# Quantised FFN, lookup-table FFN, selective scan and routed experts

A Trainium2 kernel in Tile, and a series of changes to it. Each change is traced through the code, then its result is given.

The kernel takes four batches of 512 tokens through a smoothed quantised gated FFN, an FFN whose weights are looked up in a table, a selective scan and a layer of 32 routed experts. Each stage is a Python generator. `staggered` starts the batches of `smooth_quant` at fixed distances, and `weave` interleaves whole streams by weight until every one is exhausted, so these two fix the written order. TensorE transposes and multiplies into PSUM banks shared by tag, VectorE and ScalarE evacuate and scale, GpSimd does some elementwise work and the scatters, and most loads are issued from the sync queue. Semaphores and slots are assigned by the scheduler from the data dependencies, the tags and their `bufs`; `clear` additionally holds its zeroing DMAs with `keep_in_program_order`.

## The inputs

The reference program's inputs, by name, type and shape:

~~~text
x: float32 [4, 512, 512]
fside_BxS2xS2_0: float32 [4, 512, 512]
ctx_1024: float32 [4, 512, 256]
L0_ffn_lut: float32 [16]
L0_ffn_gate_idx: int32 [1376, 512]
L0_ffn_up_idx: int32 [1376, 512]
L0_ffn_down_idx: int32 [512, 1376]
L1_xattn_in_proj_w: float32 [512, 256]
L1_xattn_conv_w: float32 [512, 1, 4]
L1_xattn_conv_b: float32 [512]
L1_xattn_x_proj_w: float32 [48, 512]
L1_xattn_dt_proj_w: float32 [512, 16]
L1_xattn_dt_proj_b: float32 [512]
L1_xattn_A_log: float32 [512, 16]
L1_xattn_D: float32 [512]
L1_ffn_gate_w: float32 [512, 32]
L1_ffn_w_gate: float32 [32, 512, 192]
L1_ffn_w_up: float32 [32, 512, 192]
L1_ffn_w_down: float32 [32, 192, 512]
~~~

## The kernel

This version passes the check below. Parts that the changes do not touch are left out, as marked.

~~~python
from contextlib import ExitStack
from itertools import chain, islice
import concourse.bass as bass
import concourse.tile as tile
from concourse import mybir
from concourse._compat import with_exitstack
from concourse.masks import make_identity, make_upper_triangular
F32 = mybir.dt.float32
BF16 = mybir.dt.bfloat16
F16 = mybir.dt.float16
I32 = mybir.dt.int32
U32 = mybir.dt.uint32
AF = mybir.ActivationFunctionType
ALU = mybir.AluOpType
AX = mybir.AxisListType
PSUM = bass.MemoryType.PSUM
DRAM = bass.MemoryType.DRAM
P = 128
NB = 4
S = 512
HID = 512
NT = NB * S // P
TPB = S // P
KH = HID // P
DC = 256
INTER = 1376
NLUT = 16
NIC = -(-INTER // P)
NST = 16
CPT = P // NST
RANK = 16
NE = 32
TOPK = 8
EI = 192
CAP = 2 * (NB * S * TOPK // NE)
SLOTS = 576
EARLY = 8
ROOM = (320, 320)
LAST = 2
LO = 32
ROW = HID + NE
LN_EPS = 1e-5
Q_EPS = 1e-6
QMAX = 127.0
MAGIC = 12582912.0
class Kernel:
    def __init__(self, tc, t):
        self.tc, self.nc, self.t = tc, tc.nc, t
    def constants(self, ctx):
        nc, tc = self.nc, self.tc
        self.const = ctx.enter_context(tc.tile_pool(name="const", bufs=1))
        self.small = ctx.enter_context(tc.tile_pool(name="small", bufs=2))
        self.dram = ctx.enter_context(tc.tile_pool(name="dram", bufs=1, space=DRAM))
        c = self.const
        self.ident = c.tile([P, P], F32, name="ident")
        make_identity(nc, self.ident)
        self.identb = c.tile([P, P], BF16, name="identb")
        nc.vector.tensor_copy(self.identb, self.ident)
        self.magic = c.tile([P, 1], F32, name="magic")
        nc.vector.memset(self.magic, MAGIC)
        self.unmagic = c.tile([P, 1], F32, name="unmagic")
        nc.vector.memset(self.unmagic, -MAGIC)
        self.half = c.tile([P, 4], F32, name="half")
        nc.vector.memset(self.half, 0.5)
        self.mhalf = c.tile([P, 4], F32, name="mhalf")
        nc.vector.memset(self.mhalf, -0.5)
        self.x = c.tile([P, NT, HID], F32, name="x")
    def banks(self, ctx, **bufs):
        self.bufs = bufs
        self.ps = ctx.enter_context(self.tc.tile_pool(name="ps", bufs=2, space=PSUM))
    def bank(self, tag, name, dtype=F32):
        return self.ps.tile([P, 512], dtype, tag=tag, name=name, bufs=self.bufs[tag])
    def ln_stats(self, src, n):
        nc = self.nc
        st = self.small.tile([P, n, 6], F32, tag="ln_st", name="ln_st")
        mv = self.small.tile([P, n, 2], F32, tag="ln_mv", name="ln_mv")
        rs = self.small.tile([P, n], F32, tag="ln_rs", name="ln_rs")
        for i in range(n):
            nc.vector.bn_stats(st[:, i, :], src[:, i, :])
            nc.vector.bn_aggr(mv[:, i, :], st[:, i, :])
        off = self.small.tile([P, n], F32, tag="ln_off", name="ln_off")
# ... lines 82 to 85 left out
        return rs, off
    def normalize(self, dst, src, stats, i):
        rs, off = stats
        self.nc.scalar.activation(dst, src, AF.Identity, bias=off[:, i : i + 1], scale=rs[:, i : i + 1])
    def layernorm(self, dst, src, n):
        stats = self.ln_stats(src, n)
        for i in range(n):
            self.normalize(dst[:, i, :], src[:, i, :], stats, i)
    def column_absmax(self, rows, n, width, name):
        nc = self.nc
        am = self.small.tile([P, KH], F32, tag=f"am_{name}", name=f"am_{name}")
        for k in range(width // P):
            pt = self.bank("t", "pt_am")
            for i in range(n):
                nc.tensor.transpose(pt[:, i * P : (i + 1) * P], rows[:, i, k * P : (k + 1) * P], self.ident)
            nc.vector.tensor_reduce(am[:, k : k + 1], pt[:, : n * P], AX.X, ALU.max, apply_absolute_value=True)
        return am
    def smoothing(self, am_x, am_w, nk):
        nc = self.nc
        s = self.small.tile([P, KH], F32, tag="s", name="s")
        inv = self.small.tile([P, KH], F32, tag="inv_s", name="inv_s")
        nc.vector.tensor_scalar(inv[:, :nk], am_w[:, :nk], Q_EPS, None, ALU.max)
        nc.vector.reciprocal(inv[:, :nk], inv[:, :nk])
        nc.vector.scalar_tensor_tensor(s[:, :nk], am_x[:, :nk], Q_EPS, inv[:, :nk], ALU.max, ALU.mult)
        nc.gpsimd.tensor_tensor(s[:, :nk], s[:, :nk], self.half[:, :nk], ALU.pow)
        nc.vector.tensor_scalar(s[:, :nk], s[:, :nk], Q_EPS, None, ALU.max)
        nc.vector.reciprocal(inv[:, :nk], s[:, :nk])
        return s, inv
    def along_free(self, col, nk, name):
        pt = self.bank("t", f"pt_{name}")
        for k in range(nk):
            self.nc.tensor.matmul(
                pt[:, k * P : (k + 1) * P],
                lhsT=col[:, k : k + 1].to_broadcast([P, P]),
                rhs=self.ident,
                start=True,
                stop=True,
            )
        return pt
    def quantize(self, pool, rows, n, width, col, name):
# ... lines 126 to 131 left out
        sc = self.small.tile([P, TPB], F32, tag=f"sc_{name}", name=f"sc_{name}")
        iv = self.small.tile([P, TPB], F32, tag="iv", name="iv")
# ... lines 134 to 141 left out
        q = pool.tile([P, n, width], BF16, tag="q", name=f"q_{name}")
        nc.scalar.activation(q, rows, AF.Identity, bias=self.unmagic)
        yield
        qT = pool.tile([P, nk, n * P], BF16, tag=f"qT_{name}", name=f"qT_{name}", bufs=1)
# ... lines 146 to 152 left out
    def scales_row(self, pool, sc, name):
        row = pool.tile([P, TPB * P], F32, tag="sc_row", name=f"row_{name}", bufs=1)
        self.nc.scalar.copy(row, self.along_free(sc, TPB, name))
        return row
    def smooth_quant(self, ap, b):
        nc, t = self.nc, self.t
        xb = self.x[:, b * TPB : (b + 1) * TPB, :]
        nc.sync.dma_start(out=xb, in_=t["x"][b].rearrange("(i p) d -> p i d", p=P))
        w = ap.tile([P, TPB, HID], F32, tag="w", name="w")
        nc.sync.dma_start(out=w, in_=t["fside"][b].rearrange("(i p) d -> p i d", p=P))
        dw = ap.tile([P, TPB, DC], F32, tag="dw", name="dw")
        nc.sync.dma_start(out=dw, in_=t["ctx"][b].rearrange("(i p) d -> p i d", p=P))
        yield
        xn = ap.tile([P, TPB, HID], F32, tag="xn", name="xn")
        self.layernorm(xn, xb, TPB)
        yield
        am_x = self.column_absmax(xn, TPB, HID, "x")
        yield
        am_w = self.column_absmax(w, TPB, HID, "w")
        yield
        am_d = self.column_absmax(dw, TPB, DC, "d")
        s, inv = self.smoothing(am_x, am_w, KH)
        yield
        xT, x_sc = yield from self.quantize(ap, xn, TPB, HID, inv, "x")
        wT, w_sc = yield from self.quantize(ap, w, TPB, HID, s, "w")
        w_row = self.scales_row(ap, w_sc, "w")
        a = ap.tile([P, TPB, DC], F32, tag="a", name="a")
        for i in range(TPB):
            ph = self.bank("m", "ph")
            for k in range(KH):
                nc.tensor.matmul(
                    ph, lhsT=xT[:, k, i * P : (i + 1) * P], rhs=wT[:, k, :], start=k == 0, stop=k == KH - 1
                )
            h = ap.tile([P, HID], F32, tag="h", name="h")
            nc.vector.scalar_tensor_tensor(h, ph, x_sc[:, i : i + 1], w_row, ALU.mult, ALU.mult)
            nc.scalar.activation(a[:, i, :], h[:, :DC], AF.Silu)
            nc.vector.tensor_tensor(a[:, i, :], a[:, i, :], h[:, DC:], ALU.mult)
            yield
        am_a = self.column_absmax(a, TPB, DC, "a")
        s, inv = self.smoothing(am_a, am_d, DC // P)
        yield
        aT, a_sc = yield from self.quantize(ap, a, TPB, DC, inv, "a")
        dT, d_sc = yield from self.quantize(ap, dw, TPB, DC, s, "d")
        d_row = self.scales_row(ap, d_sc, "d")
        for i in range(TPB):
            po = self.bank("m", "po")
            for k in range(DC // P):
                nc.tensor.matmul(
                    po, lhsT=aT[:, k, i * P : (i + 1) * P], rhs=dT[:, k, :], start=k == 0, stop=k == DC // P - 1
                )
            o = ap.tile([P, HID], F32, tag="h", name="o")
            nc.vector.scalar_tensor_tensor(o, po, a_sc[:, i : i + 1], d_row, ALU.mult, ALU.mult)
            nc.gpsimd.tensor_tensor(xb[:, i, :], xb[:, i, :], o, ALU.add)
            yield
    def lut_tables(self, c, wp):
        nc, t = self.nc, self.t
        self.wg = wp.tile([P, KH, INTER], F32, name="wg")
        self.wu = wp.tile([P, KH, INTER], F32, name="wu")
        self.wd = wp.tile([P, NIC, HID], F32, name="wd")
        all_ = c.tile([P, NLUT], F32, name="lut_all")
        nc.sync.dma_start(out=all_, in_=t["lut"].unsqueeze(0).partition_broadcast(P).rearrange("p o k -> p (o k)"))
        pi = c.tile([P, 2], I32, name="lut_pi")
        nc.gpsimd.iota(pi, pattern=[[0, 2]], base=0, channel_multiplier=1)
        nc.vector.tensor_scalar(pi[:, 0:1], pi[:, 0:1], 3, None, ALU.bitwise_and)
        nc.vector.tensor_scalar(pi[:, 1:2], pi[:, 1:2], 2, None, ALU.logical_shift_right)
        pf = c.tile([P, 2], F32, name="lut_pf")
        nc.vector.tensor_copy(pf, pi)
        lut = c.tile([P, 4], F32, name="lut")
        own = c.tile([P, 4], F32, name="lut_own")
        for v in range(4):
            nc.vector.tensor_scalar(own[:, v : v + 1], pf[:, 0:1], float(v), None, ALU.is_equal)
            entries = all_.rearrange("p (g v) -> p v g", v=4)[:, v, :]
            if v:
                nc.vector.scalar_tensor_tensor(lut, entries, own[:, v : v + 1], lut, ALU.mult, ALU.add)
            else:
                nc.vector.tensor_scalar(lut, entries, own[:, v : v + 1], None, ALU.mult)
        self.lut_v = c.tile([P, 4], F32, name="lut_v")
        for g in range(4):
            nc.vector.tensor_scalar(self.lut_v[:, g : g + 1], pf[:, 0:1], 4.0 * g, None, ALU.add)
        ci = c.tile([P, 32], I32, name="lut_ci")
        nc.gpsimd.iota(ci, pattern=[[1, 32]], base=0, channel_multiplier=0)
        cf = c.tile([P, 32], F32, name="lut_cf")
        nc.vector.tensor_copy(cf, ci)
        part = c.tile([P, 4], BF16, name="lut_part")
        parts = c.tile([P, 3, 4], F32, name="lut_parts")
        self.lut_t = c.tile([P, 3, 4, 32], BF16, name="lut_t")
        for j in range(3):
            nc.vector.tensor_copy(part, lut)
            nc.vector.tensor_copy(parts[:, j, :], part)
            nc.vector.tensor_tensor(lut, lut, parts[:, j, :], ALU.subtract)
            for g in range(4):
                nc.vector.tensor_scalar(
                    self.lut_t[:, j, g, :], cf, pf[:, 1:2], parts[:, j, g : g + 1], ALU.is_equal, ALU.mult
                )
        jobs = []
        for a in (0, INTER // 2):
            for dst, name in ((self.wg, "gate_idx"), (self.wu, "up_idx")):
                for k in range(KH):
                    jobs.append((dst[:, k, :], name, k * P, P, a, INTER // 2, INTER // 4))
        for k in range(NIC):
            rows = min(P, INTER - k * P)
            jobs.append((self.wd[:rows, k, :], "down_idx", k * P, rows, 0, HID, HID))
        self.jobs = jobs
    def lut_indices(self, jobs):
        for i, job in enumerate(jobs):
            _, name, r0, rows, a, n, _ = job
            sc = self.dram.tile([32, rows // 32, n], BF16, name=f"idx_b{i}")
            self.nc.gpsimd.dma_start(
                out=sc, in_=self.t[name][r0 : r0 + rows, a : a + n].rearrange("(c s) n -> s c n", s=32)
            )
            yield sc, job
    def lut_weights(self, pool, jobs):
        nc = self.nc
        jobs = self.lut_indices(jobs)
        ready = list(islice(jobs, 5))
        while ready:
            sc, (dst, _, _, rows, a, n, step) = ready.pop(0)
            ready.extend(islice(jobs, 1))
            ncol = rows // 32
            ix = pool.tile([P, 4 * INTER // 2], BF16, tag="ix", name="ix")
            nc.sync.dma_start(
                out=ix[:, : ncol * n],
                in_=sc.rearrange("r c n -> r (c n)").unsqueeze(1).to_broadcast([32, 4, ncol * n]),
            )
            pt = [self.bank("yd"[i], f"pw{i}") for i in range(n // step)]
            for g in range(4):
                oh = pool.tile([P, 4 * INTER // 2], BF16, tag="oh", name="oh")
                nc.vector.tensor_scalar(
                    oh[:, : ncol * n], ix[:, : ncol * n], self.lut_v[:, g : g + 1], None, ALU.is_equal
                )
                for i in range(n // step):
                    for j in range(3):
                        for c in range(ncol):
                            nc.tensor.matmul(
                                pt[i][32 * c : 32 * c + 32, :step],
                                lhsT=self.lut_t[:, j, g, :],
                                rhs=oh[:, c * n + i * step : c * n + (i + 1) * step],
                                start=g == 0 and j == 0,
                                stop=g == 3 and j == 2,
                            )
                if g == 3:
                    for i in range(n // step):
                        nc.scalar.copy(dst[:, a + i * step : a + (i + 1) * step], pt[i][:rows, :step])
                yield
    def lut_ffn(self, bp, b):
        nc = self.nc
        W = 2 * P
        for hb in range(TPB // 2):
            xb = self.x[:, b * TPB + 2 * hb : b * TPB + 2 * hb + 2, :]
            xT = bp.tile([P, KH, W], F32, tag="xT", name="xT", bufs=1)
            stats = self.ln_stats(xb, 2)
            for i in range(2):
                xn = bp.tile([P, 1, HID], F32, tag="xn", name="xn", bufs=1)
                self.normalize(xn[:, 0, :], xb[:, i, :], stats, i)
                pt = self.bank("t", "pt_x")
                for k in range(KH):
# ... lines 309 to 311 left out
            h = bp.tile([P, NIC, W], F32, tag="h", name="h", bufs=1)
            for c in range(NIC):
                m = min(P, INTER - c * P)
                pg = self.bank("m", "pgu")
                for j, w in enumerate((self.wg, self.wu)):
                    for k in range(KH):
                        nc.tensor.matmul(
# ... lines 319 to 324 left out
                g = bp.tile([P, W], F32, tag="g", name="g")
# ... lines 326 to 329 left out
            for i in range(2):
                po = self.bank("t", "po_f")
                for c in range(NIC):
# ... lines 333 to 339 left out
                    )
                nc.vector.tensor_tensor(xb[:, i, :], xb[:, i, :], po, ALU.add)
                yield
    def scan_weights(self, mp):
        nc, t = self.nc, self.t
        self.in_w = mp.tile([P, DC // P, HID], F32, name="in_w", bufs=1)
        nc.sync.dma_start(out=self.in_w, in_=t["in_w"].rearrange("(k p) e -> p k e", p=P))
        self.xp_w = mp.tile([P, KH, RANK + 2 * NST], F32, name="xp_w", bufs=1)
        nc.sync.dma_start(out=self.xp_w, in_=t["xp_w"].rearrange("(k p) e -> p k e", p=P))
        self.dt_w = mp.tile([RANK, HID], F32, name="dt_w", bufs=1)
        nc.sync.dma_start(out=self.dt_w, in_=t["dt_w"])
        self.conv_w = mp.tile([P, KH, 4], F32, name="conv_w", bufs=1)
        nc.sync.dma_start(out=self.conv_w, in_=t["conv_w"])
        self.vecs = mp.tile([P, 3, KH], F32, name="vecs", bufs=1)
        for i, v in enumerate(("conv_b", "dt_b", "D")):
            nc.sync.dma_start(out=self.vecs[:, i, :], in_=t[v])
        nc.vector.tensor_scalar(self.conv_w, self.conv_w, 0.5, None, ALU.mult)
        nc.vector.tensor_scalar(self.vecs[:, 0, :], self.vecs[:, 0, :], 0.5, None, ALU.mult)
        self.xdbl = self.dram.tile([NB, 3, NST, S], F32, name="xdbl")
        self.dts = self.dram.tile([NB, HID, 2, S], F32, name="dts")
        self.u = [None] * NB
    def tile_rows(self, wp, c):
        nc, t = self.nc, self.t
        def tl(shape, dtype, name, bufs=1):
            return c.tile(shape, dtype, tag=f"rows_{name}", name=name, bufs=bufs)
        def numbers(n, pattern):
            i = tl([P, n], I32, "num_i")
            nc.gpsimd.iota(i, pattern=pattern, base=0, channel_multiplier=0)
            f = tl([P, n], F32, "num_f")
            nc.vector.tensor_copy(f, i)
            return f
        pi = tl([P, 2], I32, "row_i")
        nc.gpsimd.iota(pi, pattern=[[0, 2]], base=0, channel_multiplier=1)
        nc.vector.tensor_scalar(pi[:, 0:1], pi[:, 0:1], CPT - 1, None, ALU.bitwise_and)
        nc.vector.tensor_scalar(pi[:, 1:2], pi[:, 1:2], 3, None, ALU.logical_shift_right)
        pf = tl([P, 2], F32, "row_f")
        nc.vector.tensor_copy(pf, pi)
        self.sum_states = wp.tile([P, 4, 32], F32, name="sum_states")
        nc.vector.tensor_scalar(
            self.sum_states.rearrange("p v m -> p (v m)"),
            numbers(P, [[-CPT, 4], [1, 32]]),
            pf[:, 0:1],
            None,
            ALU.is_equal,
        )
        log = tl([P, KH, NST], F32, "A_log")
        nc.sync.dma_start(out=log, in_=t["A_log"])
        own = tl([P, P], F32, "A_own")
        nc.vector.tensor_scalar(own, numbers(P, [[0, NST], [1, CPT]]), pf[:, 0:1], None, ALU.is_equal)
        place = tl([P, NST], F32, "A_place")
        nc.vector.tensor_scalar(place, numbers(NST, [[1, 4], [4, 4]]), pf[:, 1:2], None, ALU.is_equal)
        pa = self.bank("d", "pa")
        for e in range(KH):
            spread = tl([P, NST, CPT], F32, "A_spread")
            nc.vector.tensor_tensor(
                spread,
                own.rearrange("p (n c) -> p n c", c=CPT),
                log[:, e, :].unsqueeze(2).to_broadcast([P, NST, CPT]),
                ALU.mult,
            )
            nc.tensor.matmul(
                pa[:, e * NST : (e + 1) * NST],
                lhsT=spread.rearrange("p n c -> p (n c)"),
                rhs=place,
                start=True,
                stop=True,
            )
        self.A = wp.tile([P, KH * NST], F32, name="A")
        nc.scalar.activation(self.A, pa[:, : KH * NST], AF.Exp)
        nc.vector.tensor_scalar(self.A, self.A, -1.0, None, ALU.mult)
    def prepare(self, mp, up, b):
        nc, t = self.nc, self.t
        conv_b, dt_b, _ = (self.vecs[:, i, :] for i in range(3))
        cT = mp.tile([P, DC // P, S], F32, tag="c", name="cT", bufs=1)
        nc.sync.dma_start(out=cT, in_=t["ctxT"][b].rearrange("(k p) l -> p k l", p=P))
        u = self.u[b] = up.tile([P, KH, S], F32, tag="u", name="u", bufs=1)
        for e in range(KH):
            pi = self.bank(self.prep_tag, "pi")
            for k in range(DC // P):
                nc.tensor.matmul(
                    pi, lhsT=self.in_w[:, k, e * P : (e + 1) * P], rhs=cT[:, k, :], start=k == 0, stop=k == DC // P - 1
                )
            acc = mp.tile([P, S], F32, tag="acc", name="acc", bufs=1)
            nc.scalar.activation(
                acc, pi, AF.Identity, bias=conv_b[:, e : e + 1], scale=self.conv_w[:, e, 3:4]
            )
            for j in (2, 1, 0):
                a = 3 - j
                nc.vector.scalar_tensor_tensor(
                    acc[:, a:], pi[:, : S - a], self.conv_w[:, e, j : j + 1], acc[:, a:], ALU.mult, ALU.add
                )
            nc.scalar.activation(u[:, e, :], acc, AF.Tanh)
            nc.vector.scalar_tensor_tensor(u[:, e, :], u[:, e, :], 1.0, acc, ALU.add, ALU.mult)
            yield
        px = self.bank(self.prep_tag, "px")
        nx = RANK + 2 * NST
        for e in range(KH):
            nc.tensor.matmul(px[:nx, :], lhsT=self.xp_w[:, e, :], rhs=u[:, e, :], start=e == 0, stop=e == KH - 1)
        xd = mp.tile([P, DC // P, S], F32, tag="c", name="xd", bufs=1)[:nx, 0, :]
        nc.scalar.copy(xd, px[:nx, :])
        nc.scalar.dma_start(out=self.xdbl[b].rearrange("g n l -> (g n) l"), in_=xd)
        yield
        for e in range(KH):
            pd = self.bank(self.prep_tag, "pd")
            nc.tensor.matmul(
                pd, lhsT=self.dt_w[:, e * P : (e + 1) * P], rhs=xd[:RANK, :], start=True, stop=True
            )
            d = mp.tile([P, 2, S], F32, tag="dt", name="dt", bufs=2)
            dt, w = d[:, 0, :], d[:, 1, :]
            nc.scalar.activation(w, pd, AF.Abs, bias=dt_b[:, e : e + 1])
            nc.scalar.activation(dt, pd, AF.Relu, bias=dt_b[:, e : e + 1])
            nc.scalar.activation(w, w, AF.Exp, scale=-1.0)
            lost = mp.tile([P, S], F32, tag="acc", name="lost", bufs=1)
            nc.vector.tensor_scalar(lost, w, 1.0, -1.0, ALU.add, ALU.add)
            nc.gpsimd.tensor_tensor(lost, w, lost, ALU.subtract)
            nc.scalar.activation(w, w, AF.Ln, bias=1.0)
            nc.gpsimd.tensor_tensor(dt, dt, lost, ALU.add)
            nc.gpsimd.tensor_tensor(dt, dt, w, ALU.add)
            nc.gpsimd.tensor_tensor(w, dt, u[:, e, :], ALU.mult)
            nc.gpsimd.dma_start(out=self.dts[b, e * P : (e + 1) * P], in_=d)
            yield
    def scan(self, mp, b):
# ... lines 462 to 464 left out
        BC = mp.tile([P, 2, S], F32, tag="BC", name="BC", bufs=1)
        for g in range(2):
            nc.sync.dma_start(
                out=BC[:, g, :], in_=self.xdbl[b, 1 + g].unsqueeze(1).to_broadcast([NST, CPT, S])
            )
        for e in range(KH):
            py = self.bank("y", f"py{e}")
            for v in range(4):
                scs = []
                for j in range(4):
                    r0 = e * P + 32 * j + CPT * v
                    d = mp.tile([P, 2, S], F32, tag="d", name="d", bufs=4)
                    nc.sync.dma_start(
                        out=d, in_=self.dts[b, r0 : r0 + CPT].unsqueeze(0).to_broadcast([NST, CPT, 2, S])
                    )
# ... lines 480 to 482 left out
                    dBu = mp.tile([P, S], F32, tag="dBu", name="dBu", bufs=3)
                    product = nc.gpsimd.tensor_tensor(dBu, d[:, 1, :], BC[:, 0, :], ALU.mult)
                    sc = mp.tile([P, S], F32, tag="sc", name="sc", bufs=5)
                    if j == 0:
                        nc.vector.tensor_tensor_scan(sc, st, dBu, 0.0, ALU.mult, ALU.add)
                    else:
                        nc.vector.tensor_tensor_scan(st, st, dBu, 0.0, ALU.mult, ALU.add)
                        nc.vector.tensor_tensor(sc, st, BC[:, 1, :], ALU.mult)
                    scs.append(sc)
                    if j == 2:
                        with self.tc.issue_after(product.ins):
# ... lines 494 to 511 left out
    def gate(self, mp, b):
        nc = self.nc
        xb = self.x[:, b * TPB : (b + 1) * TPB, :]
        u = self.u[b]
        stats = self.ln_stats(xb, TPB)
        for e in range(KH):
            sz = mp.tile([P, S], F32, tag="sc", name="sz", bufs=5)
            self.normalize(sz, xb[:, e, :], stats, e)
            th = mp.tile([P, S], F32, tag="sc", name="th", bufs=5)
            nc.scalar.activation(th, sz, AF.Tanh, scale=0.5)
# ... lines 522 to 524 left out
        for e in range(KH):
            pt = self.bank("t", "pt_y")
            for i in range(TPB):
                nc.tensor.transpose(pt[:, i * P : (i + 1) * P], u[:, e, i * P : (i + 1) * P], self.ident)
            xe = xb[:, :, e * P : (e + 1) * P]
            nc.vector.tensor_tensor(xe, xe, pt.rearrange("p (i d) -> p i d", i=TPB), ALU.add)
            yield
    def routing_constants(self, rp):
        nc, t = self.nc, self.t
        c = rp
        self.gate_w = c.tile([P, KH, NE], F32, name="gate_w", bufs=1)
        nc.sync.dma_start(out=self.gate_w, in_=t["gate_w"].rearrange("(k p) e -> p k e", p=P))
        tri = c.tile([P, P], F32, tag="xn", name="tri", bufs=1)
        make_upper_triangular(nc, tri, 1.0, diag=False)
        self.tri = c.tile([P, P], BF16, name="trib", bufs=1)
        nc.vector.tensor_copy(self.tri, tri)
        self.ones = c.tile([P, P], BF16, name="ones", bufs=1)
        nc.vector.memset(self.ones, 1.0)
        def iota(n, step, base, mult, name):
            i = c.tile([P, n], I32, name=f"{name}_i", bufs=1)
            nc.gpsimd.iota(i, pattern=[[step, n]], base=base, channel_multiplier=mult)
            f = c.tile([P, n], F32, name=name, bufs=1)
            nc.vector.tensor_copy(f, i)
            return f
# ... lines 549 to 551 left out
        self.chosen = c.tile([P, NT, NE], BF16, name="chosen", bufs=1)
        self.i_lo = c.tile([P, LO], F32, name="i_lo", bufs=1)
        nc.vector.tensor_scalar(self.i_lo, self.i_e[:, :LO], 1.0, None, ALU.add)
        self.tables = [c.tile([P, NE // 4, SLOTS // LO], F32, name=f"table{g}", bufs=1) for g in range(2)]
        for table in self.tables:
            nc.vector.memset(table, 0.0)
        self.room = c.tile([P, 2, NE], F32, name="room", bufs=1)
        nc.vector.memset(self.room, float(SLOTS))
        for g, n in enumerate(ROOM):
            nc.vector.memset(self.room[:, g, :EARLY], float(n))
        self.no_row = c.tile([P, 1], F32, name="no_row", bufs=1)
        nc.vector.tensor_scalar(self.no_row, row, float(NB * S + 1), None, ALU.add)
        self.more_p = c.tile([P, 1], F32, name="more_p", bufs=1)
        nc.vector.memset(self.more_p, 0.0)
        self.seen = [c.tile([P, NE], BF16, name=f"seen{g}", bufs=1) for g in range(2)]
        for seen in self.seen:
            nc.vector.memset(seen, 0.0)
    def scratch(self, c):
        nc = self.nc
        self.xln = [
            self.dram.tile([n * S + 1, ROW], F32, name=f"xln{g}") for g, n in enumerate((NB // 2, NB))
        ]
        zero = c.tile([P, ROW], F32, name="zero")
        nc.vector.memset(zero, 0.0)
        for xln in self.xln:
            nc.sync.dma_start(out=xln[0:1, :], in_=zero[0:1, :ROW])
        self.sums = [self.dram.tile([NB * S + 2 * P, HID], F32, name=f"sums{i}") for i in range(3)]
        self.kept = self.dram.tile([NB * S, HID], F32, name="kept")
        yield
        yield from self.clear(zero)
    def clear(self, zero):
        nc = self.nc
        for s, a0 in zip(self.sums, (0, 0, NT // 2 - 2)):
            for a in range(a0, NT + 2, 3):
                z = nc.sync.dma_start(
                    out=s.rearrange("(a p) d -> p a d", p=P)[:, a : a + 3, :],
                    in_=zero[:, :HID].unsqueeze(1).to_broadcast([P, 3, HID]),
                )
                self.tc.keep_in_program_order(z)
                yield
    def route(self, rp, b):
        nc = self.nc
        t0 = b * TPB
        last = b >= NB // 2
        logits = rp.tile([P, TPB, NE], F32, tag="logits", name="logits", bufs=1)
        stats = self.ln_stats(self.x[:, t0 : t0 + TPB, :], TPB)
        for i in range(TPB):
            xn = rp.tile([P, 1, HID], F32, tag="xn", name="xn_r", bufs=1)
            self.normalize(xn[:, 0, :], self.x[:, t0 + i, :], stats, i)
            r0 = 1 + (t0 + i) * P
            for xln in self.xln[last:]:
                nc.sync.dma_start(out=xln[r0 : r0 + P, :HID], in_=xn[:, 0, :])
            nc.sync.dma_start(out=self.kept[r0 - 1 : r0 - 1 + P, :], in_=self.x[:, t0 + i, :])
            pt = self.bank("t", "pt_r")
            for k in range(KH):
                nc.tensor.transpose(pt[:, k * P : (k + 1) * P], xn[:, 0, k * P : (k + 1) * P], self.ident)
            xT = rp.tile([P, KH * P], F32, tag="xT", name="xT_r", bufs=1)
# ... lines 609 to 620 left out
        def tl(shape, dtype, name):
            return rp.tile(shape, dtype, tag=name, name=name, bufs=1)
# ... lines 623 to 641 left out
        yield
        if b == NB // 2:
            nc.vector.memset(self.seen[0][:, :EARLY], 0.0)
        w = tl([P, TPB, NE], F32, "logits")
        nc.vector.tensor_tensor(w, pr, mask, ALU.mult)
        nc.vector.tensor_tensor(w, w, m.unsqueeze(2).to_broadcast([P, TPB, NE]), ALU.mult)
        r0 = 1 + t0 * P
        for xln in self.xln[last:]:
            nc.sync.dma_start(out=xln[r0 : r0 + S, HID:].rearrange("(i p) e -> p i e", p=P), in_=w)
        yield from self.place(rp, b, mask, self.seen[0], self.tables[last], self.room[:, int(last), :])
    def place(self, rp, b, mask, seen, table, room):
        nc = self.nc
        t0 = b * TPB
        G = TPB * NE
        nhi = table.shape[2]
        pp = self.bank("t", "pp")
        for i in range(TPB):
            nc.tensor.matmul(pp[:, i * NE : (i + 1) * NE], lhsT=self.tri, rhs=mask[:, i, :], start=True, stop=False)
            nc.tensor.matmul(pp[:, i * NE : (i + 1) * NE], lhsT=self.ones, rhs=seen, start=False, stop=True)
            nc.vector.tensor_tensor(seen, seen, mask[:, i, :], ALU.add)
        pos = rp.tile([P, TPB, NE], F32, tag="pr", name="pos", bufs=1)
        nc.vector.scalar_tensor_tensor(
            pos, pp[:, :G].rearrange("p (i e) -> p i e", i=TPB), 1.0, mask, ALU.add, ALU.mult
        )
        parts = rp.tile([P, TPB, 2, NE], F32, tag="parts", name="parts", bufs=1)
        lo, hi = parts[:, :, 0, :], parts[:, :, 1, :]
        if room is not None:
            most = rp.tile([P, 1], F32, tag="most", name="most", bufs=1)
# ... lines 670 to 676 left out
        for i in range(TPB):
            pt = self.bank("t", "pt_s")
            nc.scalar.copy(pt[:, HID - 2 * NE :], parts[:, i].rearrange("p c e -> p (c e)"))
            lo_i = rp.tile([P, NE, LO], F16, tag="xT", name="lo_i", bufs=1)
# ... lines 681 to 686 left out
            hi_i = rp.tile([P, NE, nhi], F16, tag="xn", name="hi_i", bufs=1)
# ... lines 688 to 707 left out
    def slots(self, rp, tables, e0, e1, m, name):
        nc = self.nc
        nb = -(-m // P)
        tok = rp.tile([P, nb, e1 - e0], F32, tag=f"tok_{name}", name="tok", bufs=1)
# ... lines 712 to 723 left out
    def slot_tokens(self, rp, tok, m, name):
        nc = self.nc
        _, nb, ne = tok.shape
        tokens = rp.tile([P, nb, ne], I32, tag=f"tokens_{name}", name="tokens", bufs=1)
        to_f = rp.tile([P, nb, ne], F32, tag="rows_f", name="to_f", bufs=1)
        to = rp.tile([P, nb, ne], I32, tag=f"to_{name}", name="to", bufs=1)
# ... lines 730 to 738 left out
    def overflow(self, rp):
        nc = self.nc
        pc = self.bank("t", "pc")
        flag = rp.tile([P, 1], BF16, tag="flag", name="flag", bufs=1)
        nc.vector.tensor_copy(flag, self.more_p)
        nc.tensor.matmul(pc[:, :1], lhsT=self.ones, rhs=flag, start=True, stop=True)
        self.more = rp.tile([P, 1], I32, tag="more", name="more", bufs=1)
        nc.vector.tensor_scalar(self.more, pc[:, :1], 0.0, None, ALU.is_gt)
    def expert(self, ep, e, at, col, n, sums):
        nc, t = self.nc, self.t
        R = EI - P
        xln, tokens, to, lo = at
        w = ep.tile([P, KH, 2 * EI], F32, tag="egu", name="egu", bufs=3)
# ... lines 752 to 755 left out
        wd = ep.tile([P, 2, HID], F32, tag="ed", name="ed", bufs=3)
        h = ep.tile([P, 2, SLOTS], F32, tag="eh", name="eh")
# ... lines 758 to 762 left out
        for j, (b, m) in enumerate(blocks):
            xg = ep.tile([P, ROW], F32, tag="xg", name="xg", bufs=10)
# ... lines 765 to 772 left out
        xT = ep.tile([P, KH, SLOTS], F32, tag="exT", name="exT")
        gates = ep.tile([P, len(blocks)], F32, tag="gates", name="gates", bufs=3)
# ... lines 775 to 783 left out
        for z, hs in ((0, low), (low, n - low)) if n > HID else ((0, n),):
# ... lines 785 to 796 left out
            rest = [(r, a, b) for r, a, b in ((0, 0, min(cut, hs)), (P - R, cut, hs)) if a < b]
            for dst, gate, up in (
                *(
                    (h[r : r + R, 1, z + a : z + b], pg[1][:R, a:b], pg[1][P - R :, a:b])
# ... lines 801 to 803 left out
            ):
                nc.scalar.activation(dst, gate, AF.Tanh, scale=0.5)
                nc.vector.scalar_tensor_tensor(dst, dst, 1.0, gate, ALU.add, ALU.mult)
                nc.vector.scalar_tensor_tensor(dst, dst, 0.5, up, ALU.mult, ALU.mult)
        yield
        half = len(blocks) // 2
        groups = [[j, half + j] for j in range(half)]
        if len(blocks) % 2:
            groups[-1].append(len(blocks) - 1)
        for group in groups:
            po = {}
# ... lines 815 to 824 left out
            for j in group:
                b, m = blocks[j]
                y = ep.tile([P, HID], F32, tag="ey", name="ey", bufs=4)
# ... lines 828 to 831 left out
                nc.gpsimd.indirect_dma_start(
                    out=sums[j],
                    out_offset=bass.IndirectOffsetOnAxis(ap=to[:m, lo + j, col : col + 1], axis=0),
                    in_=y[:m, :],
                    in_offset=None,
# ... lines 837 to 839 left out
    def pipeline(self, experts):
        experts = list(experts)
        for e in experts[:2]:
            next(e)
        next(experts[0])
        for i, e in enumerate(experts):
            if i + 2 < len(experts):
                next(experts[i + 2])
            next(e)
            yield
            if i + 1 < len(experts):
                next(experts[i + 1])
            next(e)
            yield
    def add_sums(self, tp, sums, a0, a1, out):
        nc = self.nc
        for a in range(a0, a1, 2):
            x = self.x[:, a : a + 2, :]
            for table in sums:
                s = tp.tile([P, 2, HID], F32, tag="acc", name="acc")
                r0 = 1 + a * P
                nc.sync.dma_start(out=s, in_=table[r0 : r0 + 2 * P, :].rearrange("(i p) d -> p i d", p=P))
                nc.vector.tensor_tensor(x, s, x, ALU.add)
            if out:
# ... lines 864 to 867 left out
    def in_full(self, rp, ep, tp):
        nc = self.nc
        zero = ep.tile([P, 2 * HID], F32, tag="exT", name="zero")
        nc.vector.memset(zero, 0.0)
        run(self.clear(zero))
        nc.sync.dma_start(out=self.x, in_=self.kept.rearrange("(i p) d -> p i d", p=P))
        table = ep.tile([P, NE // 4, CAP // LO], F32, tag="xg", name="table", bufs=10)
        nc.vector.memset(table, 0.0)
        for b in range(NB):
            run(self.place(rp, b, self.chosen[:, b * TPB : (b + 1) * TPB, :], self.seen[1], table, None))
        toks = self.slots(rp, [table], 0, NE, CAP, "f")
        for e0 in range(0, NE, NE // 2):
            at = self.slot_tokens(rp, toks[:, :, e0 : e0 + NE // 2], CAP, "f")
            run(
                self.pipeline(
                    self.expert(ep, e, (self.xln[1], *at, lo // P), e - e0, HID, self.sums[:1] * 5)
                    for e in range(e0, e0 + NE // 2)
                    for lo in range(0, CAP, HID)
                )
            )
        run(self.add_sums(tp, self.sums[:1], 0, NT, True))
def run(steps):
    for _ in steps:
        pass
def staggered(gens, lag):
    step = 0
    while gens:
        for i, g in enumerate(list(gens)[: 1 + step // lag]):
            if next(g, StopIteration) is StopIteration:
                gens.remove(g)
                step -= lag
            else:
                yield
        step += 1
def weave(*streams):
    streams = [[0, n, g] for g, n in streams]
    while streams:
        s = min(streams, key=lambda s: s[0] / s[1])
        s[0] += 1
        if next(s[2], StopIteration) is StopIteration:
            streams.remove(s)
@with_exitstack
def tile_kernel(ctx: ExitStack, tc: tile.TileContext, t: dict):
    k = Kernel(tc, t)
    k.constants(ctx)
    scan = ExitStack()
    with ExitStack() as early:
        with ExitStack() as ffn:
            wp = ffn.enter_context(tc.tile_pool(name="wp", bufs=1, side="right"))
            with ExitStack() as first:
                k.banks(first, t=2, m=2, y=2, d=2)
                ap = first.enter_context(tc.tile_pool(name="ap", bufs=2))
                sq = staggered([k.smooth_quant(ap, b) for b in range(NB)], 15)
                with ExitStack() as lut:
                    lc = lut.enter_context(tc.tile_pool(name="lc", bufs=1, side="right"))
                    lp = lut.enter_context(tc.tile_pool(name="lp", bufs=2, side="right"))
                    k.lut_tables(lc, wp)
                    lookups = k.lut_weights(lp, k.jobs)
                    weave((islice(sq, 40), 40), (islice(lookups, 48), 48))
                    k.tile_rows(wp, lc)
                    weave((islice(sq, 48), 48), (lookups, 4 * len(k.jobs) - 48), (k.scratch(lc), 18))
                pp = ffn.enter_context(tc.tile_pool(name="pp", bufs=1, side="right"))
                k.scan_weights(pp)
                k.prep_tag = "y"
                preps = 2 * KH + 1
                weave((k.prepare(pp, pp, 0), preps), (sq, 30 * NB - 88))
            k.banks(early, t=2, m=2, y=1, d=3)
            k.prep_tag = "t"
            bp = ffn.enter_context(tc.tile_pool(name="bp", bufs=2, side="right"))
            rp = ctx.enter_context(tc.tile_pool(name="rp", bufs=1))
            mp = scan.enter_context(tc.tile_pool(name="mp", bufs=2))
            k.routing_constants(rp)
            steps = (TPB // 2) * (NIC + 3)
            units = KH * 16
            routes = 2 * (TPB + 1)
            ffn_ = chain(*(k.lut_ffn(bp, b) for b in range(NB)))
            run(islice(ffn_, 4))
            for b in range(NB):
                n = steps
                streams = [(k.scan(mp, b), units), (islice(ffn_, n), n)]
                if b + 1 < NB:
                    streams.append((k.prepare(pp, (pp, mp)[(b + 1) % 2], b + 1), preps))
                if b:
                    run(k.gate(mp, b - 1))
                    streams.append((k.route(rp, b - 1), routes))
                if b == NB - 1:
                    tok = k.slots(rp, k.tables[:1], 0, EARLY, ROOM[0], "a")
                    at = k.slot_tokens(rp, tok, ROOM[0], "a")
                weave(*streams)
        ep = ctx.enter_context(tc.tile_pool(name="ep", bufs=2, side="right"))
        k.gu_tag = "m"
        full, nc = SLOTS // P, tc.nc
        two = [k.sums[j % 2] for j in range(full + 1)]
        first = k.pipeline(k.expert(ep, e, (k.xln[0], *at, 0), e, ROOM[0], two) for e in range(EARLY))
        weave((chain(k.gate(mp, NB - 1), k.route(rp, NB - 1)), KH + routes), (first, 2 * EARLY))
    scan.close()
    k.banks(ctx, t=4, g=4)
    k.gu_tag = "g"
    tp = ctx.enter_context(tc.tile_pool(name="tp", bufs=6))
# ... lines 967 to 972 left out
    calls += [(e, at_b, e, ROOM[1]) for e in range(EARLY - LAST, EARLY)]
    sums = [two] * (len(calls) - LAST) + [k.sums[2:] * 3] * LAST
    late = k.pipeline(
        k.expert(ep, e, (k.xln[1], *at, 0), col, n, s) for (e, at, col, n), s in zip(calls, sums)
    )
    run(islice(late, 2 * (len(calls) - LAST)))
    weave(
        (late, 2 * LAST),
        (
# ... lines 982 to 989 left out
def _layouts(i):
    import numpy as np
    def col(v):
        return v.reshape(KH, P, *v.shape[1:]).swapaxes(0, 1)
    a = {
        "x": i["x"],
        "fside": i["fside_BxS2xS2_0"],
        "ctx": i["ctx_1024"],
        "ctxT": i["ctx_1024"].transpose(0, 2, 1),
        "lut": i["L0_ffn_lut"],
# ... lines 1000 to 1007 left out
        "dt_b": col(i["L1_xattn_dt_proj_b"]),
        "A_log": col(i["L1_xattn_A_log"]),
        "D": col(i["L1_xattn_D"]),
        "gate_w": i["L1_ffn_gate_w"],
# ... lines 1012 to 1016 left out
def kernel(**inputs):
# ... lines 1018 to 1021 left out
    t = {
        n: nc.dram_tensor(f"in_{n}", a.shape, mybir.dt.from_np(a.dtype), kind="ExternalInput").ap()
        for n, a in arrays.items()
    }
    t["out"] = nc.dram_tensor("out_0", (NB, S, HID), F32, kind="ExternalOutput").ap()
# ... lines 1027 to 1031 left out
~~~

## The check

Each version is built for the chip and then run in the instruction-level simulator with its race detector on. The run must end, and the outputs must be finite and agree with the reference within bounds. A version can fail by a data race (a PSUM bank conflict among them), a semaphore race, a deadlock, NaN or inf, wrong values, a read of memory that it has not written, or a refusal by the build. The simulator fills memory that was never written with NaN and refuses most reads of bytes that still belong to an earlier tile. Tile gives a tile its slot at its first write; tiles of one tag take their slots in the order in which the code first writes them, while other ready work may be reordered; a deadlock over slots is found when the kernel is built.

## Change 1, to the kernel above

~~~diff
--- before.py
+++ after.py
@@ -383,7 +383,7 @@
             ALU.is_equal,
         )
         log = tl([P, KH, NST], F32, "A_log")
-        nc.sync.dma_start(out=log, in_=t["A_log"])
+        self.tc.keep_in_program_order(nc.sync.dma_start(out=log, in_=t["A_log"]))
         own = tl([P, P], F32, "A_own")
         nc.vector.tensor_scalar(own, numbers(P, [[0, NST], [1, CPT]]), pf[:, 0:1], None, ALU.is_equal)
         place = tl([P, NST], F32, "A_place")
~~~

The change passes the `A_log` load in `tile_rows` to `keep_in_program_order`, so that it holds its written place. Two things are to be checked: whether the held load into `log` waits for nothing that must be scheduled behind it, and whether the held DMAs issued later by `clear` can still follow it without a cycle over slots of `lc` or `ap`.

`log` comes from `tl`, which takes it from `lc` under the tag `rows_A_log` with one buffer. It is the only tile of that tag, so its slot is free at its first write. Its source `t["A_log"]` is a kernel input that nothing writes. The hold can only put the load behind instructions written before it, and none of those reads `log`; its reader is the `spread` product further down. The load waits for nothing that stands behind it.

`k.tile_rows(wp, lc)` is written before `k.scratch(lc)` enters a `weave`, so the load precedes the DMAs of `clear`. There are 6 + 6 + 4 = 16 of these. Each reads `zero`, which one memset fills, and writes one of three DRAM tiles with names of their own. None of them takes a new slot in `lc` or `ap`.

The load needs none of these 16, and `smooth_quant` reads neither `log` nor `sums`, so it frees its `ap` slots without them. Every order edge points forward and no circle closes.

Verdict: it passes the check.

Result: the version passed the check.

## Change 2, to the kernel above

~~~diff
--- before.py
+++ after.py
@@ -574,7 +574,7 @@
         zero = c.tile([P, ROW], F32, name="zero")
         nc.vector.memset(zero, 0.0)
         for xln in self.xln:
-            nc.sync.dma_start(out=xln[0:1, :], in_=zero[0:1, :ROW])
+            self.tc.keep_in_program_order(nc.sync.dma_start(out=xln[0:1, :], in_=zero[0:1, :ROW]))
         self.sums = [self.dram.tile([NB * S + 2 * P, HID], F32, name=f"sums{i}") for i in range(3)]
         self.kept = self.dram.tile([NB * S, HID], F32, name="kept")
         yield
~~~

The change passes the two DMAs that zero row 0 of each `xln` table to `keep_in_program_order`. Two things are to be checked: whether these held writes wait only on work that can be scheduled before them, such as the memset of `zero`, and whether the held DMAs of `clear` behind them can all issue before `zero` and the `lc` pool are released.

Each of the two writes reads `zero[0:1, :ROW]` and fills row 0 of one table in `self.xln`. `zero` is the only tile of its name in `lc`, and `nc.vector.memset(zero, 0.0)` stands directly in front. The tables are two DRAM tiles with names of their own, and neither takes an SBUF slot. `route` fills rows from 1 upwards and is written in a later stage. A held write therefore waits for the memset and for work written earlier, and for nothing behind it.

`clear` then issues its DMAs in threes of 18 blocks: six for each of the first two tables and four for the third, which starts at block 6. All 16 read the same `zero`, write DRAM and take no SBUF slot.

`weave` loops `while streams`, so `k.scratch(lc)` runs to its end before the `lut` stack closes. All 18 reading DMAs are written inside the life of `lc`. `pp` is opened after that, and none of the 18 reads a `pp` tile. The release waits for them, and they wait for nothing beyond it.

Verdict: it passes the check.

Result: the version passed the check.

## Change 3, on top of change 1

~~~diff
--- before.py
+++ after.py
@@ -36,6 +36,7 @@
 SLOTS = 576
 EARLY = 8
 ROOM = (320, 320)
+AHEAD = 7
 LAST = 2
 LO = 32
 ROW = HID + NE
@@ -157,12 +158,16 @@
     def smooth_quant(self, ap, b):
         nc, t = self.nc, self.t
         xb = self.x[:, b * TPB : (b + 1) * TPB, :]
-        nc.sync.dma_start(out=xb, in_=t["x"][b].rearrange("(i p) d -> p i d", p=P))
         w = ap.tile([P, TPB, HID], F32, tag="w", name="w")
-        nc.sync.dma_start(out=w, in_=t["fside"][b].rearrange("(i p) d -> p i d", p=P))
         dw = ap.tile([P, TPB, DC], F32, tag="dw", name="dw")
-        nc.sync.dma_start(out=dw, in_=t["ctx"][b].rearrange("(i p) d -> p i d", p=P))
-        yield
+        for dst, src in ((xb, "x"), (w, "fside"), (dw, "ctx")):
+            load = nc.sync.dma_start(out=dst, in_=t[src][b].rearrange("(i p) d -> p i d", p=P))
+            if b:
+                self.tc.keep_in_program_order(load)
+        yield
+        if b:
+            for _ in range(AHEAD):
+                yield
         xn = ap.tile([P, TPB, HID], F32, tag="xn", name="xn")
         self.layernorm(xn, xb, TPB)
         yield
@@ -574,7 +579,7 @@
         zero = c.tile([P, ROW], F32, name="zero")
         nc.vector.memset(zero, 0.0)
         for xln in self.xln:
-            nc.sync.dma_start(out=xln[0:1, :], in_=zero[0:1, :ROW])
+            self.tc.keep_in_program_order(nc.sync.dma_start(out=xln[0:1, :], in_=zero[0:1, :ROW]))
         self.sums = [self.dram.tile([NB * S + 2 * P, HID], F32, name=f"sums{i}") for i in range(3)]
         self.kept = self.dram.tile([NB * S, HID], F32, name="kept")
         yield
@@ -889,13 +894,13 @@
 def run(steps):
     for _ in steps:
         pass
-def staggered(gens, lag):
+def staggered(gens, starts):
+    gens = list(zip(starts, gens))
     step = 0
     while gens:
-        for i, g in enumerate(list(gens)[: 1 + step // lag]):
-            if next(g, StopIteration) is StopIteration:
+        for g in [g for g in gens if g[0] <= step]:
+            if next(g[1], StopIteration) is StopIteration:
                 gens.remove(g)
-                step -= lag
             else:
                 yield
         step += 1
@@ -917,20 +922,20 @@
             with ExitStack() as first:
                 k.banks(first, t=2, m=2, y=2, d=2)
                 ap = first.enter_context(tc.tile_pool(name="ap", bufs=2))
-                sq = staggered([k.smooth_quant(ap, b) for b in range(NB)], 15)
+                sq = staggered([k.smooth_quant(ap, b) for b in range(NB)], (0, 8, 23, 38))
                 with ExitStack() as lut:
                     lc = lut.enter_context(tc.tile_pool(name="lc", bufs=1, side="right"))
                     lp = lut.enter_context(tc.tile_pool(name="lp", bufs=2, side="right"))
                     k.lut_tables(lc, wp)
                     lookups = k.lut_weights(lp, k.jobs)
-                    weave((islice(sq, 40), 40), (islice(lookups, 48), 48))
+                    weave((islice(sq, 49), 49), (islice(lookups, 48), 48))
                     k.tile_rows(wp, lc)
-                    weave((islice(sq, 48), 48), (lookups, 4 * len(k.jobs) - 48), (k.scratch(lc), 18))
+                    weave((islice(sq, 59), 59), (lookups, 4 * len(k.jobs) - 48), (k.scratch(lc), 18))
                 pp = ffn.enter_context(tc.tile_pool(name="pp", bufs=1, side="right"))
                 k.scan_weights(pp)
                 k.prep_tag = "y"
                 preps = 2 * KH + 1
-                weave((k.prepare(pp, pp, 0), preps), (sq, 30 * NB - 88))
+                weave((k.prepare(pp, pp, 0), preps), (sq, 33))
             k.banks(early, t=2, m=2, y=1, d=3)
             k.prep_tag = "t"
             bp = ffn.enter_context(tc.tile_pool(name="bp", bufs=2, side="right"))
~~~

The change issues later batches' loads `AHEAD` steps early, held in program order, gives `staggered` explicit starts, and holds the `xln` zero-row writes too. Two things are to be checked: whether each held load into `w` or `dw` gets its slot without needing work scheduled behind it, and whether the held `A_log`, `xln` and `clear` DMAs form no cycle with those loads.

A later batch issues its loads in its first call and then only yields for seven calls. Starts 0, 8, 23 and 38 thus put `xn` at steps 1, 16, 31 and 46, the steps a lag of 15 gives, so the compute tiles of `ap` are written in the same sequence and only the loads move. Each hold is called directly after its `dma_start`, in the order `x`, `fside`, `ctx`.

`w` and `dw` have two slots. Batches 0 and 1 take them; batch 2 waits for batch 0's reads in `column_absmax` and `quantize`, and batch 3 for batch 1's. Those reads use the older batch's own loads, which stand in front, and no DMA behind.

The `A_log` load fills the only `rows_A_log` tile. The `xln` writes and the 16 DMAs of `clear` read `zero` after its memset and write DRAM. None takes an `ap` slot, and `smooth_quant` reads none of their destinations. They can wait behind a batch load, but a hold can only put a DMA behind instructions written before it, and no batch load needs their data, so no cycle closes.

Verdict: it passes the check.

Result: the version passed the check.
